# Four-layer transformer with dense, expert and quantised feed-forward blocks

A Trainium2 kernel in raw Bass, and a series of changes to it. Each change is traced through the code, then its result is given.

The kernel runs four layers over 2048 tokens, each an attention block over 8 batches of 16 heads followed by a feed-forward block; layer 0 is dense, layers 1 and 2 have eight experts, and layer 3 is quantised. In attention TensorE works in steps of two heads: it forms the scores, transposes the row maxima taken by VectorE, forms the scores again for the exponentials on ScalarE, multiplies by the values and transposes the result for `divide`. The eight PSUM banks are handed between TensorE and its readers, and small SBUF buffers such as `qk`, `probs`, `nm`, `nmT` and `pvs` are reused in turn. The feed-forward blocks pass hidden chunks through banks 4 to 7 into `hT` by ScalarE, or by VectorE in layer 3. The handovers are ordered by semaphores whose counts follow the step, pair, batch, group, chunk or expert.

## The inputs

The reference program's inputs, by name, type and shape:

~~~text
x: float32 [8, 256, 256]
ctx_1024: float32 [8, 256, 256]
mask_Bx1xSxS2_ik1: int32 [8, 1, 256, 256]
g_xattn: float32 [4]
g_ffn: float32 [4]
L0_ffn_routing_token: float32 [256]
L0_ffn_light_gamma: float32 [256]
L0_ffn_light_w1: float32 [256, 128]
L0_ffn_light_b1: float32 [128]
L0_ffn_light_w2: float32 [128, 256]
L0_ffn_light_b2: float32 [256]
L0_ffn_heavy_gamma: float32 [256]
L0_ffn_heavy_w1: float32 [256, 1024]
L0_ffn_heavy_b1: float32 [1024]
L0_ffn_heavy_w2: float32 [1024, 256]
L0_ffn_heavy_b2: float32 [256]
L1_xattn_Wq: float32 [256, 256]
L1_xattn_bq: float32 [256]
L1_xattn_Wk: float32 [256, 256]
L1_xattn_bk: float32 [256]
L1_xattn_Wv: float32 [256, 256]
L1_xattn_bv: float32 [256]
L1_xattn_Wo: float32 [256, 256]
L1_xattn_bo: float32 [256]
L1_ffn_Wr: float32 [256, 8]
L1_ffn_W1: float32 [8, 256, 1024]
L1_ffn_b1: float32 [8, 1024]
L1_ffn_W2: float32 [8, 1024, 256]
L1_ffn_b2: float32 [8, 256]
L2_xattn_W_q: float32 [256, 256]
L2_xattn_W_k: float32 [256, 256]
L2_xattn_W_v: float32 [256, 256]
L2_xattn_W_o: float32 [256, 256]
L2_xattn_b_o: float32 [256]
L2_ffn_norm_weight: float32 [256]
L2_ffn_gate_w: float32 [8, 256]
L2_ffn_w1: float32 [8, 512, 256]
L2_ffn_b1: float32 [8, 512]
L2_ffn_w2: float32 [8, 256, 512]
L2_ffn_b2: float32 [8, 256]
L3_xattn_Wq: float32 [256, 256]
L3_xattn_bq: float32 [256]
L3_xattn_Wkv: float32 [256, 512]
L3_xattn_bkv: float32 [512]
L3_xattn_Wo: float32 [256, 256]
L3_xattn_bo: float32 [256]
L3_ffn_w1: float32 [1024, 256]
L3_ffn_conv_w: float32 [1024, 1, 3]
L3_ffn_conv_b: float32 [1024]
L3_ffn_w2: float32 [256, 1024]
~~~

## The kernel

This version passes the check below. Parts that the changes do not touch are left out, as marked.

~~~python
from contextlib import ExitStack
import numpy as np
import concourse.bass as bass
from concourse import mybir
F32 = mybir.dt.float32
F32R = mybir.dt.float32r
BF16 = mybir.dt.bfloat16
I32 = mybir.dt.int32
U32 = mybir.dt.uint32
ALU = mybir.AluOpType
ACT = mybir.ActivationFunctionType
AX = mybir.AxisListType
ds = bass.ds
P = 128
B, S, D = 8, 256, 256
HEADS, DH = 16, 16
T = B * S
TILES = T // P
KC = D // P
GROUPS = T // 512
PAIRS = HEADS // 2
STEPS = B * PAIRS
QUADS = STEPS // 2
LAYERS = 4
EXPERTS = 8
SCALE = 1.0 / DH ** 0.5
LN_EPS = 1e-5
RMS_EPS = 1e-6
MASKED = -2.0 ** 100
MAGIC = 1.5 * 2.0 ** 23
NJ = {0: 9, 1: 8, 2: 4}
NE = {0: 1, 1: EXPERTS, 2: EXPERTS}
PREP = {0: 6, 1: 3, 2: 3}
WEIGHTS = {0: (0, 0), 1: (1, 0), 2: (1 + EXPERTS // 2, EXPERTS // 2)}
RMS = (1, 5)
LNV = [8, 17, 8, 8, 8, 18, 8, 14]
RMS_AT = 11
# ... lines 38 to 40 left out
COLS = {}
# ... lines 42 to 49 left out
NCOL = _columns()
def build(nc, io, upto=8):
    ctx = ExitStack()
    with ctx:
        def sb(name, shape, dt=F32, stack=ctx):
            return stack.enter_context(nc.sbuf_tensor(name, shape, dt))
        def sem(name, n=None):
            if n is None:
                return ctx.enter_context(nc.semaphore(name))
            return [ctx.enter_context(nc.semaphore(f"{name}{i}")) for i in range(n)]
        x_res = sb("x_res", [P, TILES, D])
        wide = sb("wide", [P, KC * T])
        xnT = wide[:].rearrange("p (c t) -> p c t", c=KC)
        onat = wide[:].rearrange("p (t d) -> p t d", t=TILES)
        xng = sb("xng", [P, 2, 4, D])
        wslot = sb("wslot", [P, 2, 4096])
        wslots = wslot[:].rearrange("p s n -> p (s n)")
        wproj = sb("wproj", [P, 4, KC, D])
        sel = sb("sel", [P, 16, P], F32R)
        ident = sb("ident", [P, P])
        bar = sb("bar", [P, P], BF16)
        ones = sb("ones", [P, P])
        ones_r = sb("ones_r", [2, P], F32R)
        pick = sb("pick", [2, 2, P], F32R)
        cols = sb("cols", [P, NCOL])
        tg = sb("tg", [P, 8])
        st6 = sb("st6", [P, 2, 4, 6])
        mv = sb("mv", [P, 2, 4, 2])
        sml = sb("sml", [P, 2, 12, 4])
        s1 = sb("s1", [P, TILES])
        cw = sb("cw", [P, TILES, EXPERTS])
        bvb = sb("bvb", [P, D])
        bo_row = sb("bo_row", [1, D])
        wg = sb("wg", [P, KC, EXPERTS])
        gt = sb("gt", [P, 16, TILES])
        lgs = sb("lgs", [P, 2, 4, 8])
        mx8 = sb("mx8", [P, 2, 4, 8])
        ix8 = sb("ix8", [P, 2, 4, 8], U32)
        eq = sb("eq", [P, 2, TILES, 8])
        lgT = sb("lgT", [8, 512])
        def col(name, i=0, parts=P):
            return cols[0:parts, COLS[name][0] + i:COLS[name][0] + i + 1]
        at = ExitStack()
        q_hi = sb("q_hi", [P, KC, T], F32R, at)
        q_lo = sb("q_lo", [P, KC, T], F32R, at)
        k_hi = sb("k_hi", [P, KC, T], F32R, at)
        k_lo = sb("k_lo", [P, KC, T], F32R, at)
        vall = sb("vall", [P, TILES, D], F32, at)
        vbuf = sb("vbuf", [P, 2, 2, HEADS, 32], F32, at)
        qk = sb("qk", [P, 4, 512], F32R, at)
        probs = sb("probs", [P, 4, 512], F32, at)
        pvs = sb("pvs", [P, 2, 256], F32, at)
        nm = sb("nm", [P, 2, 2, 2], F32, at)
        nmT = sb("nmT", [2, 2, 256], F32R, at)
        rc = sb("rc", [P, 2, 2, 4], F32, at)
        ctxg = probs[:].rearrange("p (g c) t -> p g c t", g=2)
# ... lines 106 to 108 left out
        hT = sb("hT", [P, 2, 9, 512], F32, ft)
        b2f = sb("b2f", [2, EXPERTS, D], F32, ft)
        b2h = sb("b2h", [2, EXPERTS, D], F32R, ft)
        b2s = sb("b2s", [2, EXPERTS, D], F32R, ft)
        nT = sb("nT", [P, KC, T], BF16, ft)
        w1q = sb("w1q", [P, KC, H3], BF16, ft)
# ... lines 115 to 120 left out
        ft.close()
        stage_i = wslots[:, 4608:4608 + 2048].bitcast(I32).rearrange("p (b m n) -> p b m n", b=2, m=2)
        mask_b = wslots[:, 6656:6656 + 1024].bitcast(BF16).rearrange("p (b m n) -> p b m n", b=2, m=2)
        PS = ctx.enter_context(nc.psum_tensor("PS", [P, 8, 512], F32))
# ... lines 125 to 130 left out
        U = 2 * LAYERS
        ln_v, ln_a = sem("ln_v", U), sem("ln_a", U)
        xn_ready, xT_mm, xT_done = sem("xn_ready"), sem("xT_mm"), sem("xT_done", U)
        wproj_in, ctx_in = sem("wproj_in", LAYERS), sem("ctx_in", 2)
        k_mm, v_mm, q_mm = sem("k_mm", LAYERS), sem("v_mm", LAYERS), sem("q_mm", LAYERS)
        khi_done, klo_done = sem("khi_done"), sem("klo_done")
        qhi_done, qlo_done, v_done = sem("qhi_done"), sem("qlo_done"), sem("v_done", LAYERS)
        sel_mm, sel_done = sem("sel_mm"), sem("sel_done")
        nat_mm, max_done = sem("nat_mm"), sem("max_done")
        maxT_mm, maxT_done = sem("maxT_mm"), sem("maxT_done")
        sc_mm, exp_done = sem("sc_mm"), sem("exp_done")
        v_copied, pv_mm, pv_done = sem("v_copied"), sem("pv_mm"), sem("pv_done")
        oT_mm, rc_done, o_done = sem("oT_mm"), sem("rc_done"), sem("o_done")
        mask_in, mask_done = sem("mask_in", 2), sem("mask_done")
        o_staged, oTr_mm, oTr_done = sem("o_staged"), sem("oTr_mm"), sem("oTr_done")
        wo_mm, xo_done = sem("wo_mm"), sem("xo_done", LAYERS)
        lg_mm, lg_done = sem("lg_mm", LAYERS), sem("lg_done", LAYERS)
        lgn_mm, route_v, route_e = sem("lgn_mm", LAYERS), sem("route_v", LAYERS), sem("route_e", LAYERS)
        w_in, wg_in, b2_in, prep = sem("w_in", 2), sem("wg_in"), sem("b2_in", LAYERS), sem("prep", LAYERS)
        h_mm, h_done = sem("h_mm", LAYERS), sem("h_done", LAYERS)
        y_mm, y_done = sem("y_mm", LAYERS), sem("y_done", LAYERS)
        w3_in = sem("w3_in")
        q3_mm, q3_v, q3_p = sem("q3_mm"), sem("q3_v"), sem("q3_p")
        mx3_mm, bc_done, tap_done, cv_v, cv_done = sem("mx3_mm"), sem("bc_done"), sem("tap_done"), sem("cv_v"), sem("cv_done")
        silu_done, n2_done = sem("silu_done"), sem("n2_done")
        out_done = sem("out_done")
        lo_l = [l for l in range(LAYERS) if 2 * l < upto]
        ffn = lambda l: 2 * l + 1 < upto
        def ln_ready(l, u):
            if u == 0:
                return x_in, 16
            if u % 2:
                return xo_done[l], (1 if l == 0 else B)
            return y_done[l - 1], 4 * GROUPS * NE[l - 1]
        block = ctx.enter_context(nc.Block())
        @block.sync
        def _(sp):
            sp.dma_start(x_res[:], io["x"].rearrange("(t p) d -> p t d", p=P)).then_inc(x_in, 16)
            for dst, name in ((xng[:].rearrange("p a b c -> p (a b c)"), "sel"), (ident[:], "ident"), (cols[:], "cols"),
                              (lgT[0:2, 0:256], "pick")):
                sp.dma_start(dst, io[name]).then_inc(const_in, 16)
            sp.dma_start(vall[:], io["ctx"].rearrange("(t p) d -> p t d", p=P)).then_inc(v0_in, 16)
            def load_feed(l):
                if l == 0:
                    sp.dma_start(wslots[:, 0:KC * NJ[0] * P].rearrange("p (c h) -> p c h", c=KC),
                                 io["W1_0"].rearrange("(c p) h -> p c h", p=P)).then_inc(w_in[0], 16)
                    sp.dma_start(wslots[:, 2304:2304 + NJ[0] * D].rearrange("p (j d) -> p j d", d=D),
                                 io["W2_0"].rearrange("(j p) d -> p j d", p=P)).then_inc(w_in[0], 16)
            def expert_slot(l, e):
                n = NJ[l] * P
                def load(slot, ex):
                    sp.dma_start(wslot[:, slot, 0:KC * n].rearrange("p (c h) -> p c h", c=KC),
                                 io[f"W1_{l}"][ds(ex * D, D), :].rearrange("(c p) h -> p c h", p=P)
                                 ).then_inc(w_in[slot], 16)
                    sp.dma_start(wslot[:, slot, KC * n:KC * n + NJ[l] * D].rearrange("p (j d) -> p j d", d=D),
                                 io[f"W2_{l}"][ds(ex * n, n), :].rearrange("(j p) d -> p j d", p=P)
                                 ).then_inc(w_in[slot], 16)
                return load
            for l in lo_l:
# ... lines 190 to 199 left out
                if l in (1, 2):
                    sp.wait_ge(y_mm[l - 1], GROUPS * NE[l - 1])
                    if l == 1:
                        sp.wait_ge(mask_done, B)
                        sp.wait_ge(sc_mm, 2 * STEPS)
                    for e in range(2):
# ... lines 206 to 209 left out
                if l == 3:
                    sp.wait_ge(y_mm[2], GROUPS * NE[2])
                    sp.dma_start(wslot[:, 0, 0:2048].rearrange("p (c h) -> p c h", c=KC),
                                 io["W1_3"].rearrange("(c p) h -> p c h", p=P)).then_inc(w3_in, 16)
# ... lines 214 to 229 left out
                if l == 0:
                    def load_mask(b, p):
                        for m, name in enumerate(("mask", "maskT")):
                            sp.dma_start(stage_i[:, p, m].rearrange("p (a n) -> p a n", a=2),
                                         io[name][ds(b * S, S), :].rearrange("(a p) n -> p a n", p=P)
                                         ).then_inc(mask_in[p], 16)
                    for p in range(2):
                        load_mask(p, p)
                    with sp.Fori(1, B // 2) as i:
                        for p in range(2):
                            sp.wait_ge(mask_done, 2 * i + p - 1)
                            load_mask(2 * i + p, p)
                if not ffn(l):
# ... lines 243 to 247 left out
                if l in (1, 2):
                    load = expert_slot(l, 0)
                    with sp.Fori(1, EXPERTS // 2) as i:
                        for p in range(2):
                            sp.wait_ge(y_mm[l], GROUPS * (2 * i + p - 1))
                            load(p, 2 * i + p)
            if upto == 8:
# ... lines 255 to 266 left out
        @block.gpsimd
        def _(pool):
            nc.gpsimd.memset(vbuf[:, :, :, :, DH:DH + 1], 1.0).then_inc(padded, 1)
            nc.gpsimd.memset(vbuf[:, :, :, :, DH + 1:32], 0.0).then_inc(padded, 1)
            for l in lo_l:
                if l:
                    pool.wait_ge(y_done[l - 1], 4 * GROUPS * NE[l - 1])
                    nc.gpsimd.memset(vbuf[:, :, :, :, DH:DH + 1], 1.0).then_inc(padded, 1)
                    nc.gpsimd.memset(vbuf[:, :, :, :, DH + 1:32], 0.0).then_inc(padded, 1)
                def copy_v(b, p):
                    nc.gpsimd.tensor_copy(
                        vbuf[:, p, :, :, 0:DH],
                        vall[:, ds(2 * b, 2), :].rearrange("p t (h d) -> p t h d", d=DH)).then_inc(v_copied, 1)
                if l:
                    pool.wait_ge(v_done[l], GROUPS)
                else:
                    pool.wait_ge(v0_in, 16)
                for p in range(2):
                    copy_v(p, p)
                with pool.Fori(1, B // 2) as i:
                    for p in range(2):
                        b = 2 * i + p
                        pool.wait_ge(pv_mm, STEPS * l + PAIRS * (b - 1))
                        copy_v(b, p)
                if l:
                    def stage_o(b, p):
                        nc.gpsimd.tensor_copy(xng[:, p, 0:2, :], onat[:, ds(2 * b, 2), :]).then_inc(o_staged, 1)
                    pool.wait_ge(o_done, QUADS * (l + 1))
                    for p in range(2):
                        stage_o(p, p)
                    with pool.Fori(1, B // 2) as i:
                        for p in range(2):
                            pool.wait_ge(oTr_mm, B * (l - 1) + 2 * i + p - 1)
                            stage_o(2 * i + p, p)
        @block.tensor
        def _(pe):
            pe.wait_ge(const_in, 64)
            pe.wait_ge(consts, 4)
            def transposes(u, g, p):
                pe.wait_ge(xn_ready, GROUPS * u + g + 1)
                if not (isinstance(g, int) and g == 0):
                    pe.wait_ge(qlo_done if u == 0 else xT_done[u], g)
                for c in range(KC):
                    for t in range(4):
                        mm = pe.transpose(PS[:, c, t * P:(t + 1) * P], xng[:, p, t, c * P:(c + 1) * P], ident[:])
                mm.then_inc(xT_mm, 1)
            def project(l, g, p, turn=1):
# ... lines 314 to 369 left out
            def scores_nat(l, s, k, b, j):
                pe.wait_ge(sel_done, s + 1)
                if l == 0 and k % PAIRS == 0:
                    pe.wait_ge(mask_done, b + 1)
                for h in range(2):
                    rows = slice(64 * h, 64 * h + 3 * DH)
                    if not (isinstance(s, int) and s == 0):
                        pe.wait_ge(max_done, 2 * (s - 1) + h + 1)
                    for qt in range(2):
                        mm = pe.matmul(PS[:, 1 + h, qt * S:(qt + 1) * S], qk[rows, k % 4, qt * P:(qt + 1) * P],
                                       qk[rows, k % 4, 256:512], start=(l > 0 or qt == 0), stop=(l > 0),
                                       skip_group_check=(l == 0))
                    if l == 0:
                        mm = pe.matmul(PS[:, 1 + h, :], bar[:], mask_b[:, (k // PAIRS) % 2, 0], start=False,
                                       stop=True, skip_group_check=True)
                    mm.then_inc(nat_mm, 1)
            def max_rows(l, s, k, b, j):
                pe.wait_ge(max_done, 2 * s + 2)
                if not (isinstance(s, int) and s == 0):
                    pe.wait_ge(maxT_done, s)
                for qt in range(2):
                    mm = pe.transpose(PS[0:2, 6, qt * P:(qt + 1) * P], nm[:, k % 2, qt, :], ident[:])
                mm.then_inc(maxT_mm, 1)
            def scores_key(l, s, k, b, j):
                pe.wait_ge(maxT_done, s + 1)
                for h in range(2):
                    rows = slice(64 * h, 64 * h + 3 * DH)
                    if not (isinstance(s, int) and s == 0):
                        pe.wait_ge(exp_done, 2 * (s - 1) + h + 1)
                    for kt in range(2):
                        pe.matmul(PS[:, 3 + h, kt * S:(kt + 1) * S], qk[rows, k % 4, 256 + kt * P:256 + (kt + 1) * P],
                                  qk[rows, k % 4, 0:256], start=(kt == 0), stop=False, skip_group_check=True)
                    if l == 0:
                        pe.matmul(PS[:, 3 + h, :], bar[:], mask_b[:, (k // PAIRS) % 2, 1], start=False,
                                  stop=False, skip_group_check=True)
                    pe.matmul(PS[:, 3 + h, :], pick[:, h, :], nmT[:, k % 2, :].unsqueeze(1).broadcast_to([2, 2, 256]),
                              start=False, stop=True, skip_group_check=True).then_inc(sc_mm, 1)
            def times_v(l, s, k, b, j):
                pe.wait_ge(exp_done, 2 * s + 2)
                if k % PAIRS == 0:
                    pe.wait_ge(v_copied, B * l + b + 1)
                    if isinstance(s, int) and s % STEPS == 0:
                        pe.wait_ge(padded, 2 * (l + 1))
                if k % 2 == 0 and not (isinstance(s, int) and s < 2):
                    pe.wait_ge(pv_done, j)
                for h in range(2):
                    strip = 32 * (2 * (k % 2) + h)
                    head = 2 * (k % PAIRS) + h
                    for kt in range(2):
                        mm = pe.matmul(PS[strip:strip + 32, 5, 0:256],
                                       vbuf[:, (k // PAIRS) % 2, kt, head, :],
                                       probs[:, 2 * (k % 2) + h, kt * S:(kt + 1) * S],
                                       start=(kt == 0), stop=(kt == 1))
                mm.then_inc(pv_mm, 1)
            def back(l, s, k, b, j):
                if k % 2 == 0:
                    return
                pe.wait_ge(pv_done, j + 1)
                if not (isinstance(s, int) and s < 2):
                    pe.wait_ge(o_done, j)
                for qt in range(2):
                    mm = pe.transpose(PS[:, 7, qt * P:(qt + 1) * P], pvs[:, k // 2 % 2, qt * P:(qt + 1) * P],
                                      ident[:])
                mm.then_inc(oT_mm, 1)
            def out_project(l, b, p):
                first = isinstance(b, int)
                b0 = B * (l - 1) + b
                pe.wait_ge(o_staged, b0 + 1)
                if not first:
                    pe.wait_ge(oTr_done, b0 - 1)
                for kc in range(KC):
                    for qt in range(2):
                        mm = pe.transpose(PS[:, p, kc * 256 + qt * P:kc * 256 + (qt + 1) * P],
                                          xng[:, p, qt, kc * P:(kc + 1) * P], ident[:])
                mm.then_inc(oTr_mm, 1)
                pe.wait_ge(oTr_done, b0 + 1)
                if not first:
                    pe.wait_ge(xo_done[l], b - 1)
                for qt in range(2):
                    o = PS[:, 2 + p, qt * D:(qt + 1) * D]
                    pe.matmul(o, ones[0:1, :], bo_row[:], start=True, stop=False)
                    for kc in range(KC):
                        mm = pe.matmul(o, oTs[:, p, kc * 256 + qt * P:kc * 256 + (qt + 1) * P], wproj[:, 3, kc, :],
                                       start=False, stop=(kc == KC - 1))
                mm.then_inc(wo_mm, 1)
            def router(l, g, p):
# ... lines 456 to 470 left out
                mm.then_inc(lgn_mm[l], 1)
            def hidden(l, n, e, g, slot, j, turn):
                nj = NJ[l]
                if j == 0:
                    pe.wait_ge(w_in[slot], 32 * (WEIGHTS[l][slot] + turn))
                at0 = isinstance(n, int) and n == 0
                if j >= 4:
                    pe.wait_ge(h_done[l], nj * n + j - 3)
                elif not at0:
                    last = max(x for x in range(nj) if x % 4 == j)
                    pe.wait_ge(h_done[l], nj * n - nj + last + 1)
                w1 = wslots[:, 0:KC * nj * P] if l == 0 else wslot[:, slot, 0:KC * nj * P]
                w1 = w1.rearrange("p (c h) -> p c h", c=KC)
# ... lines 484 to 486 left out
                mm.then_inc(h_mm[l], 1)
            def outputs(l, n, e, p, slot, j):
                nj = NJ[l]
                pe.wait_ge(h_done[l], nj * n + j + 1)
                if j == 0 and not (isinstance(n, int) and n < 2):
                    pe.wait_ge(y_done[l], 4 * n - 4)
# ... lines 493 to 503 left out
                if j == nj - 1:
                    mm.then_inc(y_mm[l], 1)
            def feed_pair(l, n, e, g, slot, turn=1):
                nj = NJ[l]
                todo = [(p, j) for p in range(2) for j in range(nj)]
                hidden(l, n, e, g, slot, 0, turn)
                for at, (p, j) in enumerate(todo):
                    if at + 1 < len(todo):
                        p1, j1 = todo[at + 1]
                        hidden(l, n + p1, e, g + p1, slot, j1, turn)
                    outputs(l, n + p, e, p, slot, j)
            for l in lo_l:
# ... lines 516 to 529 left out
                if l:
                    pe.wait_ge(o_done, QUADS * (l + 1))
                    for p in range(2):
                        out_project(l, p, p)
# ... lines 534 to 544 left out
                def norm(g, p):
                    transposes(u, g, p)
                    if l in (1, 2):
                        router(l, g, p)
# ... lines 549 to 568 left out
                else:
                    def quantised(g, p):
                        first = isinstance(g, int) and g == 0
                        pe.wait_ge(q3_p, Q3P * g + 1)
                        for t in range(4):
                            mm = pe.transpose(PS[:, 2, t * P:(t + 1) * P],
                                              q3g[:, p, 0, t:t + 1].broadcast_to([P, P]), ident[:])
                        mm.then_inc(mx3_mm, 1)
                        for c in range(NJ3):
                            if c >= 4:
                                pe.wait_ge(h_done[3], NJ3 * g + c - 3)
                            elif not first:
                                pe.wait_ge(h_done[3], NJ3 * g + c - 3)
                            elif c == 0:
                                pe.wait_ge(xT_done[u], GROUPS)
                                pe.wait_ge(q3_v, 10)
                            for kc in range(KC):
                                mm = pe.matmul(PS[:, 4 + c % 4, :], w1q[:, kc, c * P:(c + 1) * P],
                                               nT[:, kc, ds(g * 512, 512)], start=(kc == 0), stop=(kc == KC - 1))
                            mm.then_inc(h_mm[3], 1)
                        pe.wait_ge(q3_p, Q3P * g + 2)
                        for t in range(4):
                            mm = pe.transpose(PS[:, 2, t * P:(t + 1) * P], amx[:, t * P:(t + 1) * P], ident[:])
                        mm.then_inc(mx3_mm, 1)
                        pe.wait_ge(q3_p, Q3P * g + 5)
                        for t in range(4):
                            mm = pe.transpose(PS[:, 3, t * P:(t + 1) * P],
                                              q3g[:, p, 2, t:t + 1].broadcast_to([P, P]), ident[:])
                        mm.then_inc(mx3_mm, 1)
                        pe.wait_ge(n2_done, g + 1)
                        if not first:
                            pe.wait_ge(y_done[3], 4 * g)
                        for t in range(4):
                            for c in range(NJ3):
                                mm = pe.matmul(PS[:, t // 2, (t % 2) * D:(t % 2 + 1) * D], n2[:, c, t * P:(t + 1) * P],
                                               w2q[:, c, :], start=(c == 0), stop=(c == NJ3 - 1))
                        mm.then_inc(y_mm[3], 1)
                    for p in range(2):
                        quantised(p, p)
# ... lines 608 to 611 left out
        def _(act):
            act.wait_ge(const_in, 64)
            nc.scalar.activation(tg[:], cols[:, COLS["gate"][0]:COLS["gate"][0] + 8], ACT.Tanh).then_inc(gates, 1)
            def roots(u, g, p):
                act.wait_ge(ln_v[u], LNV[u] * g + 3)
                nc.scalar.activation(sml[:, p, 1, :], sml[:, p, 0, :], ACT.Sqrt).then_inc(ln_a[u], 1)
                if u in RMS:
                    act.wait_ge(ln_v[u], LNV[u] * g + RMS_AT)
                    nc.scalar.activation(sml[:, p, 7, :], sml[:, p, 6, :], ACT.Sqrt).then_inc(ln_a[u], 1)
# ... lines 621 to 648 left out
            def take_stack(l, s, k):
                act.wait_ge(sel_mm, s + 1)
                if not (isinstance(s, int) and s < 4):
                    act.wait_ge(sc_mm, 2 * s - 6)
                nc.scalar.activation(qk[:, k % 4, :], PS[:, 0, :], ACT.Identity).then_inc(sel_done, 1)
            def exps(l, s, k):
                for h in range(2):
                    act.wait_ge(sc_mm, 2 * s + h + 1)
                    if h == 0 and not (isinstance(s, int) and s < 2):
                        act.wait_ge(pv_mm, s - 1)
                    nc.scalar.activation(probs[:, 2 * (k % 2) + h, :], PS[:, 3 + h, :], ACT.Exp, scale=SCALE
                                         ).then_inc(exp_done, 1)
            def attend(l, i):
                for k in range(2 * PAIRS):
                    take_stack(l, STEPS * l + 2 * PAIRS * i + k, k)
                    n = k - 3
                    if n >= 0 or not isinstance(i, int):
                        exps(l, STEPS * l + 2 * PAIRS * i + n, n % (2 * PAIRS))
            def take_oT(l, b, p):
                b0 = B * (l - 1) + b
                act.wait_ge(oTr_mm, b0 + 1)
                if not isinstance(b, int):
                    act.wait_ge(wo_mm, b0 - 1)
                nc.scalar.activation(oTs[:, p, :], PS[:, p, :], ACT.Identity).then_inc(oTr_done, 1)
            def norm(l, g, p):
                u = 2 * l + 1
                at = ds(g * 512, 512)
                act.wait_ge(xT_mm, GROUPS * u + g + 1)
                for c in range(KC):
                    ins = nc.scalar.activation(nT[:, c, at] if l == 3 else xnT[:, c, at], PS[:, c, :], ACT.Identity,
                                               scale=col("norm_w", c) if l == 2 else 1.0)
                ins.then_inc(xT_done[u], 1)
                if l in (1, 2):
                    act.wait_ge(lg_mm[l], g + 1)
                    if not (isinstance(g, int) and g == 0):
                        act.wait_ge(lgn_mm[l], g)
                    nc.scalar.activation(lgT[:], PS[0:8, 2, :], ACT.Identity).then_inc(lg_done[l], 1)
            def feed(l, n, e, p):
                nj = NJ[l]
                for j in range(nj):
                    act.wait_ge(h_mm[l], nj * n + j + 1)
                    if j == 0 and not (isinstance(n, int) and n < 2):
                        act.wait_ge(y_mm[l], n - 1)
                    b1 = COLS[f"b1_{l}"][0]
                    bias = cols[:, b1 + j:b1 + j + 1] if l == 0 else cols[:, ds(e * nj + (b1 + j), 1)]
                    nc.scalar.activation(hT[:, p, j, :], PS[:, 4 + j % 4, :], ACT.Gelu, bias=bias).then_inc(h_done[l], 1)
            for l in lo_l:
                for p in range(2):
                    project(l, p, p)
                with act.Fori(1, GROUPS // 2) as i:
                    for p in range(2):
                        project(l, 2 * i + p, p, i + 1)
                attend(l, 0)
                with act.Fori(1, B // 2) as i:
                    attend(l, i)
                for n in range(-3, 0):
                    exps(l, STEPS * (l + 1) + n, n % (2 * PAIRS))
                if l:
                    for p in range(2):
                        take_oT(l, p, p)
                    with act.Fori(1, B // 2) as i:
                        for p in range(2):
                            take_oT(l, 2 * i + p, p)
                if not ffn(l):
                    continue
                u = 2 * l + 1
                def norm_pair(g):
                    for p in range(2):
                        roots(u, g + p, p)
                    for p in range(2):
                        norm(l, g + p, p)
                norm_pair(0)
                with act.Fori(1, GROUPS // 2) as i:
                    norm_pair(2 * i)
                if l in (1, 2):
                    act.wait_ge(route_v[l], 5 * GROUPS)
                    nc.scalar.activation(gt[:, 3, :], gt[:, 2, :], ACT.Exp).then_inc(route_e[l], 1)
                if l == 0:
                    for n in range(GROUPS):
                        feed(0, n, 0, n % 2)
                elif l < 3:
                    for n in range(2):
                        feed(l, n, 0, n % 2)
                    for n in range(2, GROUPS):
                        feed(l, n, 0, n % 2)
                    with act.Fori(1, EXPERTS) as e:
                        for g in range(GROUPS):
                            feed(l, GROUPS * e + g, e, g % 2)
                else:
                    def quantised(g, p):
                        act.wait_ge(mx3_mm, 3 * g + 1)
                        nc.scalar.activation(bcast[:, p, :], PS[:, 2, :], ACT.Identity).then_inc(bc_done, 1)
                        for c in range(NJ3 + 1):
                            if c < NJ3:
                                act.wait_ge(h_done[3], NJ3 * g + c + 1)
                                nc.scalar.activation(hT[:, 1, c, :], hT[:, 0, c, :], ACT.Identity,
                                                     scale=col("conv_w", NJ3 + c), bias=col("conv_b", c)
                                                     ).then_inc(tap_done, 1)
                            if c:
                                act.wait_ge(cv_done, NJ3 * g + c)
                                nc.scalar.activation(hT[:, 1, c - 1, :], hT[:, 1, c - 1, :], ACT.Silu
                                                     ).then_inc(silu_done, 1)
                        act.wait_ge(q3_p, Q3P * g + Q3P)
                        if not (isinstance(g, int) and g == 0):
                            act.wait_ge(y_mm[3], g)
                        nc.scalar.activation(n2[:].rearrange("p c t -> p (c t)"),
                                             hT[:, 0, 0:NJ3, :].rearrange("p c t -> p (c t)"), ACT.Identity,
                                             bias=-MAGIC).then_inc(n2_done, 1)
                    for p in range(2):
                        quantised(p, p)
# ... lines 759 to 762 left out
        def _(dve):
            dve.wait_ge(const_in, 64)
            nc.vector.tensor_copy(sel[:].rearrange("p a b -> p (a b)"), xng[:].rearrange("p a b c -> p (a b c)")
                                  ).then_inc(consts, 1)
            nc.vector.tensor_scalar(bar[:], ident[:], MASKED, None, ALU.mult).then_inc(consts, 1)
            nc.vector.tensor_copy(pick[:].rearrange("p a b -> p (a b)"), lgT[0:2, 0:256]).then_inc(consts, 1)
            nc.vector.memset(ones[:], 1.0)
# ... lines 770 to 774 left out
                def then(ins):
                    nonlocal k
                    k += 1
                    ins.then_inc(ln_v[u], 1)
                    dve.wait_ge(ln_v[u], LNV[u] * g + k)
# ... lines 780 to 789 left out
                def then(ins):
                    nonlocal k
                    k += 1
                    ins.then_inc(ln_v[u], 1)
                    dve.wait_ge(ln_v[u], LNV[u] * g + k)
# ... lines 795 to 847 left out
            def project(l, g, p):
                layernorm(l, 2 * l, g, p)
                at = ds(g * 512, 512)
                if l:
# ... lines 852 to 867 left out
                    for oc in range(KC):
                        ins = nc.vector.scalar_tensor_tensor(
                            q_lo[:, oc, at], PS[:, 6 + oc, :], col(f"bq{l}", oc) if l != 2 else 0.0,
                            q_hi[:, oc, at].bitcast(F32), ALU.add, ALU.subtract)
                    ins.then_inc(qlo_done, 1)
# ... lines 873 to 878 left out
                                            ).then_inc(qlo_done, 1)
            def maxima(l, s, k):
                for h in range(2):
                    dve.wait_ge(nat_mm, 2 * s + h + 1)
                    if h == 0 and not (isinstance(s, int) and s < 2):
                        dve.wait_ge(maxT_mm, s - 1)
                    nc.vector.tensor_reduce(nm[:, k % 2, :, h], PS[:, 1 + h, :].rearrange("p (q n) -> p q n", q=2),
                                            AX.X, ALU.max, negate=True).then_inc(max_done, 1)
            def take_maxT(l, s, k):
                dve.wait_ge(maxT_mm, s + 1)
                if not (isinstance(s, int) and s < 2):
                    dve.wait_ge(sc_mm, 2 * s - 2)
                nc.vector.tensor_copy(nmT[:, k % 2, :], PS[0:2, 6, 0:256]).then_inc(maxT_done, 1)
            def take_pv(l, s, k, j):
                dve.wait_ge(pv_mm, s + 1)
                if not (isinstance(s, int) and s < 4):
                    dve.wait_ge(oT_mm, j - 1)
                nc.vector.tensor_copy(pvs[:, k // 2 % 2, :], PS[:, 5, 0:256]).then_inc(pv_done, 1)
            def divide(l, s, k, b, j):
                dve.wait_ge(oT_mm, j + 1)
                m = k // 2 % 2
                o = PS[:, 7, 0:256].rearrange("p (q h d) -> p q h d", q=2, h=4)
                nc.vector.reciprocal(rc[:, m], o[:, :, :, DH]).then_inc(rc_done, 1)
                dve.wait_ge(rc_done, j + 1)
                at = 64 * (k % PAIRS // 2)
                nc.vector.tensor_tensor(
                    onat[:, ds(2 * b, 2), at:at + 64].rearrange("p q (h d) -> p q h d", d=DH), o[:, :, :, 0:DH],
                    rc[:, m].unsqueeze(3).broadcast_to([P, 2, 4, DH]), ALU.mult).then_inc(o_done, 1)
            def make_mask(i, p):
                dve.wait_ge(mask_in[p], 32 * (i + 1))
                if not isinstance(i, int):
                    dve.wait_ge(sc_mm, 2 * PAIRS * (2 * i + p - 1))
                nc.vector.tensor_scalar(mask_b[:, p], stage_i[:, p], 0.0, None, ALU.is_equal).then_inc(mask_done, 1)
            def attend_turn(l, i, k, last=False):
                s0 = STEPS * (l + 1) if last else STEPS * l + 2 * PAIRS * i
# ... lines 914 to 930 left out
            def add_out(l, b, p):
                dve.wait_ge(wo_mm, B * (l - 1) + b + 1)
                x = x_res[:, ds(2 * b, 2), :].rearrange("p t d -> p (t d)")
                nc.vector.scalar_tensor_tensor(x, PS[:, 2 + p, :], tg[:, l:l + 1], x, ALU.mult, ALU.add
                                               ).then_inc(xo_done[l], 1)
            def route(l, g, p):
                k = 5 * g
                def then(ins):
                    nonlocal k
                    k = k + 1
                    ins.then_inc(route_v[l], 1)
                    dve.wait_ge(route_v[l], k)
# ... lines 943 to 954 left out
                def then(ins):
                    nonlocal k
                    k += 1
                    ins.then_inc(route_v[l], 1)
                    dve.wait_ge(route_v[l], k)
# ... lines 960 to 978 left out
            def add_feed(l, n, e, g, p):
                dve.wait_ge(y_mm[l], n + 1)
                if not (isinstance(n, int) and n < GROUPS):
                    dve.wait_ge(y_done[l], 4 * n - 12)
# ... lines 983 to 987 left out
            for l in lo_l:
# ... lines 989 to 1006 left out
                else:
                    dve.wait_ge(o_done, QUADS)
                    x = x_res[:].rearrange("p t d -> p (t d)")
                    nc.vector.scalar_tensor_tensor(x, wide[:], tg[:, 0:1], x, ALU.mult, ALU.add).then_inc(xo_done[0], 1)
# ... lines 1011 to 1023 left out
                    def then3(ins):
                        nonlocal k3
                        k3 += 1
                        ins.then_inc(q3_v, 1)
                        dve.wait_ge(q3_v, k3)
# ... lines 1029 to 1042 left out
                def norm_pair(g):
                    for p in range(2):
                        layernorm(l, u, g + p, p)
                    if l in (1, 2):
                        for p in range(2):
                            route(l, g + p, p)
# ... lines 1049 to 1064 left out
                else:
                    def quantised(g, p):
                        first = isinstance(g, int) and g == 0
                        k = Q3P * g
                        done = 0
                        def then(ins):
                            nonlocal done
                            done += 1
                            ins.then_inc(q3_p, 1)
                            dve.wait_ge(q3_p, k + done)
                        q = lambda n: q3g[:, p, n, :]
                        two = lambda ap: ap.rearrange("p (b t) -> p b t", b=2)
                        then(nc.vector.tensor_copy(q(0), s1[:, ds(4 * g, 4)]))
                        dve.wait_ge(bc_done, g + 1)
                        if not first:
                            dve.wait_ge(n2_done, g)
                        for c in range(NJ3 + 1):
                            if c < NJ3:
                                dve.wait_ge(h_mm[3], NJ3 * g + c + 1)
                                nc.vector.tensor_tensor(hT[:, 0, c, :], PS[:, 4 + c % 4, :], bcast[:, p, :], ALU.mult
                                                        ).then_inc(h_done[3], 1)
                            if c:
                                m = c - 1
                                dve.wait_ge(tap_done, NJ3 * g + c)
                                h, y = two(hT[:, 0, m, :]), two(hT[:, 1, m, :])
                                nc.vector.scalar_tensor_tensor(y[:, :, 1:S], h[:, :, 0:S - 1], col("conv_w", m),
                                                               y[:, :, 1:S], ALU.mult, ALU.add).then_inc(cv_v, 1)
                                dve.wait_ge(cv_v, NJ3 * g + c)
                                nc.vector.scalar_tensor_tensor(y[:, :, 0:S - 1], h[:, :, 1:S], col("conv_w", 2 * NJ3 + m),
                                                               y[:, :, 0:S - 1], ALU.mult, ALU.add).then_inc(cv_done, 1)
                        dve.wait_ge(silu_done, NJ3 * g + NJ3)
                        then(nc.vector.tensor_reduce(amx[:], hT[:, 1, 0:NJ3, :].rearrange("p c t -> p t c"), AX.X, ALU.max,
                                                     apply_absolute_value=True))
                        dve.wait_ge(mx3_mm, 3 * g + 2)
                        then(nc.vector.tensor_reduce(q(1), PS[:, 2, :].rearrange("p (t n) -> p t n", t=4), AX.X, ALU.max))
                        then(nc.vector.tensor_scalar(q(3), q(1), 1e-5, 1.0 / 127.0, ALU.max, ALU.mult))
                        then(nc.vector.reciprocal(q(2), q(3)))
                        then(nc.vector.tensor_scalar(q(1), q(3), q3[:, 6:7], None, ALU.mult))
                        dve.wait_ge(mx3_mm, 3 * g + 3)
                        h = hT[:, 0, 0:NJ3, :]
                        then(nc.vector.tensor_tensor(h, hT[:, 1, 0:NJ3, :],
                                                     PS[:, 3, :].unsqueeze(1).broadcast_to([P, NJ3, 512]), ALU.mult))
                        h = h.rearrange("p c t -> p (c t)")
                        then(nc.vector.tensor_scalar(h, h, 127.0, MAGIC, ALU.min, ALU.add))
                        assert done == Q3P
                        dve.wait_ge(y_mm[3], g + 1)
                        for t in range(4):
                            x = x_res[:, ds(4 * g + t, 1), :].rearrange("p a d -> p (a d)")
                            nc.vector.scalar_tensor_tensor(x, PS[:, t // 2, (t % 2) * D:(t % 2 + 1) * D],
                                                           q3g[:, p, 1, t:t + 1], x, ALU.mult, ALU.add
                                                           ).then_inc(y_done[3], 1)
# ... lines 1116 to 1171 left out
def kernel(**inputs):
# ... lines 1173 to 1176 left out
    io = {name: nc.dram_tensor(name + "_dram", a.shape, mybir.dt.from_np(a.dtype), kind="ExternalInput").ap()
          for name, a in arrays.items()}
    io["out"] = nc.dram_tensor("out_dram", (T, D), F32, kind="ExternalOutput").ap()
# ... lines 1180 to 1183 left out
~~~

## The check

Each version is built for the chip and then run in the instruction-level simulator with its race detector on. The run must end, and the outputs must be finite and agree with the reference within bounds. A version can fail by a data race (a PSUM bank conflict among them), a semaphore race, a deadlock, NaN or inf, wrong values, a read of memory that it has not written, or a refusal by the build. The simulator fills memory that was never written with NaN and refuses most reads of bytes that still belong to an earlier tile.

## Change 1, to the kernel above

~~~diff
--- before.py
+++ after.py
@@ -87,6 +87,7 @@
         ix8 = sb("ix8", [P, 2, 4, 8], U32)
         eq = sb("eq", [P, 2, TILES, 8])
         lgT = sb("lgT", [8, 512])
+        b1cur = sb("b1cur", [P, 2, 8])
         def col(name, i=0, parts=P):
             return cols[0:parts, COLS[name][0] + i:COLS[name][0] + i + 1]
         at = ExitStack()
@@ -148,6 +149,7 @@
         lgn_mm, route_v, route_e = sem("lgn_mm", LAYERS), sem("route_v", LAYERS), sem("route_e", LAYERS)
         w_in, wg_in, b2_in, prep = sem("w_in", 2), sem("wg_in"), sem("b2_in", LAYERS), sem("prep", LAYERS)
         h_mm, h_done = sem("h_mm", LAYERS), sem("h_done", LAYERS)
+        b1_done = sem("b1_done", LAYERS)
         y_mm, y_done = sem("y_mm", LAYERS), sem("y_done", LAYERS)
         w3_in = sem("w3_in")
         q3_mm, q3_v, q3_p = sem("q3_mm"), sem("q3_v"), sem("q3_p")
@@ -298,6 +300,18 @@
                         for p in range(2):
                             pool.wait_ge(oTr_mm, B * (l - 1) + 2 * i + p - 1)
                             stage_o(2 * i + p, p)
+                if l in (1, 2) and ffn(l):
+                    def stage_b1(e, slot):
+                        nc.gpsimd.tensor_copy(b1cur[:, slot, 0:NJ[l]],
+                                              cols[:, ds(COLS[f"b1_{l}"][0] + e * NJ[l], NJ[l])]).then_inc(b1_done[l], 1)
+                    for e in range(2):
+                        if l == 2:
+                            pool.wait_ge(h_done[1], EXPERTS * GROUPS * NJ[1])
+                        stage_b1(e, e)
+                    with pool.Fori(1, EXPERTS // 2) as i:
+                        for slot in range(2):
+                            pool.wait_ge(h_done[l], NJ[l] * GROUPS * (2 * i + slot - 1))
+                            stage_b1(2 * i + slot, slot)
         @block.tensor
         def _(pe):
             pe.wait_ge(const_in, 64)
@@ -683,14 +697,16 @@
                     if not (isinstance(g, int) and g == 0):
                         act.wait_ge(lgn_mm[l], g)
                     nc.scalar.activation(lgT[:], PS[0:8, 2, :], ACT.Identity).then_inc(lg_done[l], 1)
-            def feed(l, n, e, p):
+            def feed(l, n, e, p, slot=0):
                 nj = NJ[l]
                 for j in range(nj):
                     act.wait_ge(h_mm[l], nj * n + j + 1)
-                    if j == 0 and not (isinstance(n, int) and n < 2):
-                        act.wait_ge(y_mm[l], n - 1)
-                    b1 = COLS[f"b1_{l}"][0]
-                    bias = cols[:, b1 + j:b1 + j + 1] if l == 0 else cols[:, ds(e * nj + (b1 + j), 1)]
+                    if j == 0:
+                        if not (isinstance(n, int) and n < 2):
+                            act.wait_ge(y_mm[l], n - 1)
+                        if l:
+                            act.wait_ge(b1_done[l], e + 1)
+                    bias = col("b1_0", j) if l == 0 else b1cur[:, slot, j:j + 1]
                     nc.scalar.activation(hT[:, p, j, :], PS[:, 4 + j % 4, :], ACT.Gelu, bias=bias).then_inc(h_done[l], 1)
             for l in lo_l:
                 for p in range(2):
@@ -727,13 +743,13 @@
                     for n in range(GROUPS):
                         feed(0, n, 0, n % 2)
                 elif l < 3:
-                    for n in range(2):
-                        feed(l, n, 0, n % 2)
-                    for n in range(2, GROUPS):
-                        feed(l, n, 0, n % 2)
-                    with act.Fori(1, EXPERTS) as e:
+                    for e in range(2):
                         for g in range(GROUPS):
-                            feed(l, GROUPS * e + g, e, g % 2)
+                            feed(l, GROUPS * e + g, e, g % 2, e)
+                    with act.Fori(1, EXPERTS // 2) as i:
+                        for slot in range(2):
+                            for g in range(GROUPS):
+                                feed(l, GROUPS * (2 * i + slot) + g, 2 * i + slot, g % 2, slot)
                 else:
                     def quantised(g, p):
                         act.wait_ge(mx3_mm, 3 * g + 1)
~~~

The change has GPSIMD copy each expert's first-layer biases into a two-slot buffer `b1cur`, signalled by `b1_done`, and makes `feed` read them there in a loop over expert pairs. Two things are to be checked: whether the `h_done` waits before `stage_b1` keep a slot intact until its last `feed` read, and whether `b1_done[l]` at `e + 1` means that expert `e`'s biases are in `slot`.

Each expert makes four `feed` calls of `NJ[l]` activations, and each activation adds one to `h_done[l]` in ScalarE's FIFO order. In the loop a slot last held expert 2i + slot − 2, whose final read brings `h_done[l]` to `NJ[l]` · 4 · (2i + slot − 1). GPSIMD waits for exactly that before `stage_b1(2 * i + slot, slot)`. Layer 2's first two copies wait for `h_done[1]` at 8 · 4 · 8 = 256, the whole of layer 1. A slot is refilled only after its last read.

`stage_b1` adds one to `b1_done[l]` per expert, in order 0 to 7, so e + 1 means that expert e's copy has landed. `feed` receives `e` as slot for experts 0 and 1, then `slot` for expert 2i + slot, matching the copies, and n still runs from 0 to 31 in order. Each copy moves `NJ[l]` columns, 8 or 4, into a slot of 8, starting at `COLS[f"b1_{l}"][0] + e * NJ[l]`, so chunk `j` is the column that the old index named. `cols` is loaded by then: GPSIMD has passed `o_done`, raised by VectorE after its `const_in` wait.

Verdict: it passes the check.

Result: the version passed the check.

## Change 2, to the kernel above

~~~diff
--- before.py
+++ after.py
@@ -385,10 +385,11 @@
                     mm.then_inc(nat_mm, 1)
             def max_rows(l, s, k, b, j):
                 pe.wait_ge(max_done, 2 * s + 2)
-                if not (isinstance(s, int) and s == 0):
-                    pe.wait_ge(maxT_done, s)
+                if not (isinstance(s, int) and s < 2):
+                    pe.wait_ge(maxT_done, s - 1)
                 for qt in range(2):
-                    mm = pe.transpose(PS[0:2, 6, qt * P:(qt + 1) * P], nm[:, k % 2, qt, :], ident[:])
+                    at = (k % 2) * 256 + qt * P
+                    mm = pe.transpose(PS[0:2, 6, at:at + P], nm[:, k % 2, qt, :], ident[:])
                 mm.then_inc(maxT_mm, 1)
             def scores_key(l, s, k, b, j):
                 pe.wait_ge(maxT_done, s + 1)
@@ -410,13 +411,14 @@
                     pe.wait_ge(v_copied, B * l + b + 1)
                     if isinstance(s, int) and s % STEPS == 0:
                         pe.wait_ge(padded, 2 * (l + 1))
-                if k % 2 == 0 and not (isinstance(s, int) and s < 2):
-                    pe.wait_ge(pv_done, j)
+                if k % 2 == 0 and not (isinstance(s, int) and s < 4):
+                    pe.wait_ge(pv_done, j - 1)
+                at = (k // 2 % 2) * 256
                 for h in range(2):
                     strip = 32 * (2 * (k % 2) + h)
                     head = 2 * (k % PAIRS) + h
                     for kt in range(2):
-                        mm = pe.matmul(PS[strip:strip + 32, 5, 0:256],
+                        mm = pe.matmul(PS[strip:strip + 32, 5, at:at + 256],
                                        vbuf[:, (k // PAIRS) % 2, kt, head, :],
                                        probs[:, 2 * (k % 2) + h, kt * S:(kt + 1) * S],
                                        start=(kt == 0), stop=(kt == 1))
@@ -425,10 +427,11 @@
                 if k % 2 == 0:
                     return
                 pe.wait_ge(pv_done, j + 1)
-                if not (isinstance(s, int) and s < 2):
-                    pe.wait_ge(o_done, j)
+                if not (isinstance(s, int) and s < 4):
+                    pe.wait_ge(o_done, j - 1)
+                at = (k // 2 % 2) * 256
                 for qt in range(2):
-                    mm = pe.transpose(PS[:, 7, qt * P:(qt + 1) * P], pvs[:, k // 2 % 2, qt * P:(qt + 1) * P],
+                    mm = pe.transpose(PS[:, 7, at + qt * P:at + (qt + 1) * P], pvs[:, k // 2 % 2, qt * P:(qt + 1) * P],
                                       ident[:])
                 mm.then_inc(oT_mm, 1)
             def out_project(l, b, p):
@@ -888,16 +891,18 @@
                 dve.wait_ge(maxT_mm, s + 1)
                 if not (isinstance(s, int) and s < 2):
                     dve.wait_ge(sc_mm, 2 * s - 2)
-                nc.vector.tensor_copy(nmT[:, k % 2, :], PS[0:2, 6, 0:256]).then_inc(maxT_done, 1)
+                at = (k % 2) * 256
+                nc.vector.tensor_copy(nmT[:, k % 2, :], PS[0:2, 6, at:at + 256]).then_inc(maxT_done, 1)
             def take_pv(l, s, k, j):
                 dve.wait_ge(pv_mm, s + 1)
                 if not (isinstance(s, int) and s < 4):
                     dve.wait_ge(oT_mm, j - 1)
-                nc.vector.tensor_copy(pvs[:, k // 2 % 2, :], PS[:, 5, 0:256]).then_inc(pv_done, 1)
+                at = (k // 2 % 2) * 256
+                nc.vector.tensor_copy(pvs[:, k // 2 % 2, :], PS[:, 5, at:at + 256]).then_inc(pv_done, 1)
             def divide(l, s, k, b, j):
                 dve.wait_ge(oT_mm, j + 1)
                 m = k // 2 % 2
-                o = PS[:, 7, 0:256].rearrange("p (q h d) -> p q h d", q=2, h=4)
+                o = PS[:, 7, m * 256:m * 256 + 256].rearrange("p (q h d) -> p q h d", q=2, h=4)
                 nc.vector.reciprocal(rc[:, m], o[:, :, :, DH]).then_inc(rc_done, 1)
                 dve.wait_ge(rc_done, j + 1)
                 at = 64 * (k % PAIRS // 2)
~~~

The change splits banks 5, 6 and 7 into alternating 256-column halves for `times_v`, `max_rows` and `back`, moves their readers to match, and relaxes the producers' waits by one turn. Two things are to be checked: whether every reader picks the half its producer wrote for that turn, and whether the relaxed `pv_done`, `maxT_done` and `o_done` waits still cover the last read of each half.

`max_rows` writes bank 6 at `(k % 2) * 256`, and `take_maxT` reads from the same expression. `times_v` and `take_pv` both use `(k // 2 % 2) * 256` in bank 5. `back` uses it in bank 7, where `divide` reads from `m * 256` with `m = k // 2 % 2`. Every reader picks its producer's half.

`maxT_done` at s − 1 counts copies through step s − 2, the previous user of the half, and `j - 1` on `pv_done` and `o_done` reaches back to pair j − 2. Each half is covered, but both halves lie in one bank. At step 1 the guard `s < 2` skips the `maxT_done` wait, and `max_rows` goes ahead on `max_done` at 4, which counts the reductions in `maxima`, not `take_maxT`'s copy. Its transpose writes partitions 0 and 1 of bank 6, unguarded against step 0's copy from the same partitions. The Trainium skill's PSUM page counts that as a collision whatever the columns. Bank 5 shares the fault but first changes half at step 2, so bank 6 races first.

Verdict: it fails with a data race.

Result: the version failed with a data race.

~~~text
PsumBankConflict: PSUM bank conflict (core 0): PE WRITE(PS) and the earlier DVE READ(PS) both use PSUM bank 6, partitions 0-31, and nothing orders them: the earlier instruction is DVE instruction #91 and engine PE is only synchronized with DVE instructions through #90. Two engines may not access one 2048-byte PSUM bank within the same 32-partition quadrant at the same time, reads included and whether or not their bytes overlap (here partitions 0-1 on DVE and 0-1 on PE): the bank is one single-ported RAM per partition and the hardware does not arbitrate. On trn2 the NEFF runs to completion and NRT reports TRAINIUM_NC_ERROR_TYPE_PSUM_COLLISION (NRT_EXEC_COMPLETED_WITH_ERR, code 1004), a colliding read can return corrupted data and a colliding Activation or DVE write is mostly dropped; measured for every pairing of a PE write, an Activation read or write and a DVE read or write in one block, clean across quadrants and across banks. Order the two with a semaphore wait, or put them on different banks. (neuron-cc's scheduler fences such pairs, in a pass concourse does not run; Tile serializes the accesses to each PSUM bank.)
[cut]
~~~

## Change 3, on top of change 1

~~~diff
--- before.py
+++ after.py
@@ -904,7 +904,8 @@
                 dve.wait_ge(maxT_mm, s + 1)
                 if not (isinstance(s, int) and s < 2):
                     dve.wait_ge(sc_mm, 2 * s - 2)
-                nc.vector.tensor_copy(nmT[:, k % 2, :], PS[0:2, 6, 0:256]).then_inc(maxT_done, 1)
+                at = (k % 2) * 256
+                nc.vector.tensor_copy(nmT[:, k % 2, :], PS[0:2, 6, at:at + 256]).then_inc(maxT_done, 1)
             def take_pv(l, s, k, j):
                 dve.wait_ge(pv_mm, s + 1)
                 if not (isinstance(s, int) and s < 4):
~~~

The change makes `take_maxT` read bank 6 at a column offset of `(k % 2) * 256` instead of always at column 0. Two things are to be checked: whether the columns `take_maxT` reads are those `max_rows` wrote for the same step, and whether the `maxT_mm` and `sc_mm` waits still order that read and the write of `nmT[:, k % 2, :]`.

`max_rows` transposes into `PS[0:2, 6, qt * P:(qt + 1) * P]` for `qt` 0 and 1, which is columns 0 to 255 at every step. `take_maxT` now reads 256 columns from `(k % 2) * 256`. Step 0 reads what was written. At step 1 of layer 0, `k` is 1 and the copy takes columns 256 to 511, beside the transposes' output. The printed whole-bank uses of bank 6 come later: `PS[:, 4 + j % 4, :]` and `PS[:, 4 + c % 4, :]` belong to the feed-forward blocks, and `PS[:, 6 + oc, :]` in VectorE's `project` is indented below `if l:`, while this step belongs to layer 0.

`maxT_mm` at s + 1 is raised by the second transpose of step s, and matmuls complete in program order, so columns 0 to 255 are ready. `sc_mm` at 2s − 2 counts two heads per step through step s − 2, the last reader of `nmT[:, k % 2, :]`. Both orderings hold, but a wait cannot fill columns outside the producer's range. The first odd step therefore reads PSUM that was never written, and `nmT` would receive something other than the negated maxima.

Verdict: it reads memory that it has not written, or goes out of bounds.

Result: the version read memory that it had not written, or went out of bounds.

~~~text
RuntimeError: Attempt to read data for psum tensor PS (id: 1) accessed memory that's uninitialized
~~~

## Change 4, on top of change 1

~~~diff
--- before.py
+++ after.py
@@ -701,12 +701,10 @@
                 nj = NJ[l]
                 for j in range(nj):
                     act.wait_ge(h_mm[l], nj * n + j + 1)
-                    if j == 0:
-                        if not (isinstance(n, int) and n < 2):
-                            act.wait_ge(y_mm[l], n - 1)
-                        if l:
-                            act.wait_ge(b1_done[l], e + 1)
-                    bias = col("b1_0", j) if l == 0 else b1cur[:, slot, j:j + 1]
+                    if j == 0 and not (isinstance(n, int) and n < 2):
+                        act.wait_ge(y_mm[l], n - 1)
+                    b1 = COLS[f"b1_{l}"][0]
+                    bias = cols[:, b1 + j:b1 + j + 1] if l == 0 else cols[:, ds(e * nj + (b1 + j), 1)]
                     nc.scalar.activation(hT[:, p, j, :], PS[:, 4 + j % 4, :], ACT.Gelu, bias=bias).then_inc(h_done[l], 1)
             for l in lo_l:
                 for p in range(2):
~~~

The change returns `feed` to reading its bias directly from `cols` and drops its `b1_done` wait, while `stage_b1` keeps filling `b1cur`. Two things are to be checked: whether the `cols` index built from `e`, which is `2 * i + slot` in the loop, selects expert `e`'s bias for chunk `j`, and whether GPSIMD's staging still runs to its end without disturbing other work.

`feed` takes `cols[:, ds(e * nj + (b1 + j), 1)]`, where `b1` is `COLS[f"b1_{l}"][0]`. With `e` equal to 0 or 1, or to 2i + slot in the loop, this is the column that `stage_b1` would have copied to position `j`. The right bias is selected.

GPSIMD still runs to its end, since its waits name `h_done`, which `feed` keeps raising. In layer 1 it writes slot 0 for expert 0, then at i = 1 waits for `h_done[1]` at 8 · 4 · 1 = 32 and writes slot 0 again for expert 2. In the version it starts from, those 32 activations came after `act.wait_ge(b1_done[l], e + 1)`, so 32 implied that expert 0's copy had landed. With that wait gone, `h_done` says nothing about the copy. The Trainium skill's GPSIMD page says that completion gates only what waits on the instruction's semaphore and does not hold back the next Pool instruction. Two writes of `b1cur` are thus unsynchronized. On a chip the output would not suffer, because the diff removes the read of `b1cur`.

Verdict: it fails with a data race.

Result: the version failed with a data race.

~~~text
RaceCondition: Single-core race (core 0)
WRITE(b1cur) without proper synchronization with prior op WRITE(b1cur) which is Pool instruction #33, but this WRITE is only synchronized with Pool instructions through #32.
Prior Instruction I-416 :  PL TensorCopy out=[dt.float32@b1cur_set:[[16, 128], [1, 8]]] in=[dt.float32@cols_set+29:[[168, 128], [1, 8]]]  update:S[b1_done1]++1
Current Instruction I-430 :  PL TensorCopy out=[dt.float32@b1cur_set:[[16, 128], [1, 8]]] in=[dt.float32@cols_set:R[Pool_tmp_437][[168, 128], [1, 8]]]  update:S[b1_done1]++1
~~~
